# Rebalancing work between engines: initialisation of the K one-rows, statistics placement, and the FFN's normalisation, residual add, output evacuation and first GELU

A Trainium2 kernel in raw Bass, reviewed for correctness before it was run.

## The reference

~~~python
import numpy as np
import jax
import jax.numpy as jnp
def _softmax(x, axis=-1):
    return jax.nn.softmax(x, axis=axis)
def _gelu(x):
    return jax.nn.gelu(x, approximate=True)
def _silu(x):
    return jax.nn.silu(x)
def _sigmoid(x):
    return jax.nn.sigmoid(x)
def _layernorm(x, axis=-1, eps=1e-05):
    m = jnp.mean(x, axis=axis, keepdims=True)
    v = jnp.var(x, axis=axis, keepdims=True)
    return (x - m) / jnp.sqrt(v + eps)
def _scatter_add(tgt, idx, src, axis=0):
    return tgt.at[idx].add(src)
def _segment_sum(src, seg, n):
    return jax.ops.segment_sum(src, seg, n)
kernel_name = 'mk_seq_preln_d1_jaxref_r8_f7b0b5'
def setup_inputs(seed: int=0):
    np.random.seed(seed)
    _w = jnp.asarray
    def _L0_attn_setup():
        import jax, jax.numpy as jnp
        import numpy as np
        import math
        DIM, NHEAD, WINDOW = (128, 16, 128)
        DK = DIM // NHEAD
        key = jax.random.key(seed)
        k1, k2, k3 = jax.random.split(key, 3)
        x = jax.random.normal(k1, (4, 256, DIM), dtype=jnp.float32)
        w_qkv = jax.random.normal(k2, (3 * DIM, DIM), dtype=jnp.float32) * (1.0 / math.sqrt(DIM))
        w_proj = jax.random.normal(k3, (DIM, DIM), dtype=jnp.float32) * (1.0 / math.sqrt(DIM))
        return {'x': x, 'w_qkv': w_qkv, 'w_proj': w_proj}
    _L0_attn_in = _L0_attn_setup()
    def _L0_ffn_setup():
        import jax, jax.numpy as jnp
        import numpy as np
        TOPK = 8
        BN_EPS = 1e-05
        key = jax.random.key(seed)
        ks = jax.random.split(key, 5)
        b, n, d = (2, 128, 128)
        h, nk, kd = (8, 32, 128)
        ne = nk * nk
        scale = 0.02
        return {'inputs': jax.random.normal(ks[0], (b, n, d), jnp.float32), 'gamma': jnp.ones((d,), jnp.float32), 'beta': jnp.zeros((d,), jnp.float32), 'w_q': jax.random.normal(ks[1], (2 * h * kd, d), jnp.float32) * scale, 'keys': jax.random.normal(ks[2], (h, nk, 2, kd), jnp.float32) * scale, 'key_in': jax.random.normal(ks[3], (ne, d), jnp.float32) * scale, 'key_out': jax.random.normal(ks[4], (ne, d), jnp.float32) * scale}
    _L0_ffn_in = _L0_ffn_setup()
    _d = {'L0_attn_x': _L0_attn_in['x'], 'L0_attn_w_qkv': _L0_attn_in['w_qkv'], 'L0_attn_w_proj': _L0_attn_in['w_proj'], 'L0_ffn_gamma': _L0_ffn_in['gamma'], 'L0_ffn_beta': _L0_ffn_in['beta'], 'L0_ffn_w_q': _L0_ffn_in['w_q'], 'L0_ffn_keys': _L0_ffn_in['keys'], 'L0_ffn_key_in': _L0_ffn_in['key_in'], 'L0_ffn_key_out': _L0_ffn_in['key_out']}
    _x0 = _d['L0_attn_x']
    _d['L0_attn_x'] = jax.random.normal(jax.random.fold_in(jax.random.key(seed), 1), (16, 512, 128), dtype=_x0.dtype)
    del _x0
    return _d
def reference(L0_attn_x, L0_attn_w_qkv, L0_attn_w_proj, L0_ffn_gamma, L0_ffn_beta, L0_ffn_w_q, L0_ffn_keys, L0_ffn_key_in, L0_ffn_key_out):
    def _L0_attn_ref(x, w_qkv, w_proj):
        import jax, jax.numpy as jnp
        import numpy as np
        import math
        DIM, NHEAD, WINDOW = (128, 16, 128)
        DK = DIM // NHEAD
        B, T, C = x.shape
        qkv = jnp.einsum('btc,oc->bto', x, w_qkv)
        q, k, v = jnp.split(qkv, 3, axis=-1)
        def heads(t):
            return t.reshape(B, T, NHEAD, DK).transpose(0, 2, 1, 3)
        q, k, v = (heads(q), heads(k), heads(v))
        attn = jnp.einsum('bhqd,bhkd->bhqk', q, k) / math.sqrt(DK)
        idx = jnp.arange(T)
        mask = jnp.abs(idx[None, :] - idx[:, None]) > WINDOW
        attn = jnp.where(mask[None, None], -1000000000.0, attn)
        p = jax.nn.softmax(attn, axis=-1)
        out = jnp.einsum('bhqk,bhkd->bhqd', p, v)
        out = out.transpose(0, 2, 1, 3).reshape(B, T, C)
        return jnp.einsum('btc,oc->bto', out, w_proj)
    def _L0_ffn_ref(inputs, gamma, beta, w_q, keys, key_in, key_out):
        import jax, jax.numpy as jnp
        import numpy as np
        TOPK = 8
        BN_EPS = 1e-05
        b, n, d = inputs.shape
        h, nk, _, kd = keys.shape
        k = TOPK
        x = inputs.reshape(b * n, d)
        mu = jnp.mean(x, axis=0)
        var = jnp.mean(jnp.square(x - mu), axis=0)
        xn = (x - mu) * jax.lax.rsqrt(var + BN_EPS) * gamma + beta
        q = (xn @ w_q.T).reshape(b, n, 2, h, kd).transpose(2, 0, 1, 3, 4)
        sim = jnp.einsum('pbnhd,hkpd->pbnhk', q, keys)
        s, i = jax.lax.top_k(sim, k)
        sx, sy = (s[0], s[1])
        ix, iy = (i[0], i[1])
        all_scores = (sx[..., :, None] + sy[..., None, :]).reshape(b, n, h, k * k)
        all_idx = (ix[..., :, None] * nk + iy[..., None, :]).reshape(b, n, h, k * k)
        scores, pk = jax.lax.top_k(all_scores, k)
        idx = jnp.take_along_axis(all_idx, pk, axis=-1)
        w_down = key_in[idx]
        w_up = key_out[idx]
        o = jnp.einsum('bnd,bnhkd->bnhk', inputs, w_down)
        o = jax.nn.gelu(o, approximate=False) * jax.nn.softmax(scores, axis=-1)
        return jnp.einsum('bnhk,bnhkd->bnd', o, w_up)
    x = L0_attn_x
    x = x + _L0_attn_ref(_layernorm(x, axis=-1), L0_attn_w_qkv, L0_attn_w_proj)
    x = x + _L0_ffn_ref(_layernorm(x, axis=-1), L0_ffn_gamma, L0_ffn_beta, L0_ffn_w_q, L0_ffn_keys, L0_ffn_key_in, L0_ffn_key_out)
    return x
_drawn_inputs = setup_inputs
def setup_inputs(seed=0):
    import zlib
    import numpy as np
    out = dict(_drawn_inputs(seed))
    spreads = {'L0_ffn_gamma': (1.0, 0.6), 'L0_ffn_beta': (0.0, 0.8)}
    factors = {'L0_ffn_w_q': 8.0, 'L0_ffn_keys': 8.0, 'L0_ffn_key_in': 8.0, 'L0_ffn_key_out': 8.0}
    for name, (base, spread) in spreads.items():
        noise = np.random.default_rng([zlib.crc32(name.encode()), seed]).standard_normal(out[name].shape)
        drawn = base * np.exp(spread * noise) if base else spread * noise
        out[name] = jnp.asarray(drawn.astype(out[name].dtype))
    for name, factor in factors.items():
        out[name] = (out[name] * factor).astype(out[name].dtype)
    return out
~~~

## The kernel before

This version passed the check below.

Parts that the change does not touch are left out, as marked.

~~~python
from contextlib import ExitStack
import concourse.bass as bass
from concourse import mybir
F32 = mybir.dt.float32
BF16 = mybir.dt.bfloat16
ACT = mybir.ActivationFunctionType
ALU = mybir.AluOpType
AX = mybir.AxisListType
P = 128
SEQS = 16
T = 512
TILES = T // P
H = 16
DK = P // H
EPS = 1e-5
TERMS = 9
KQ = TERMS * DK
SHIFT = 3
SLOT_V, SLOT_PT = 32, 1280
def attention(nc, ctx, x, w_qkvT, w_projT, identb, band, w_q, keysT, idf, bnst, KM, extra, x1_out, x2T_out):
    def sb(name, shape, dt=F32):
        return ctx.enter_context(nc.sbuf_tensor(name, shape, dt))
    def ps(name, shape, dt=F32):
        return ctx.enter_context(nc.psum_tensor(name, shape, dt))
    def sem(name):
        return ctx.enter_context(nc.semaphore(name))
# ... lines 27 to 29 left out
    q_parts = nc.dram_tensor("q_parts", (3, P, T), BF16, kind="Internal").ap()
    k_parts = nc.dram_tensor("k_parts", (3, P, T), BF16, kind="Internal").ap()
    m_parts = nc.dram_tensor("m_parts", (3, H, T), BF16, kind="Internal").ap()
    wq = sb("wq", [P, 3 * P])
    wp = sb("wp", [P, P])
    WQF = sb("WQF", [P, 2 * FH, P])
    KT = sb("KT", [P, 2 * FH * NK])
# ... lines 37 to 51 left out
    Q = [sb(f"Q{b}", [P, H, T], BF16) for b in range(2)]
    K = [sb(f"K{b}", [P, H, T], BF16) for b in range(2)]
    V = [sb(f"V{b}", [P, TILES, H, SLOT_V]) for b in range(2)]
# ... lines 55 to 57 left out
    PT = sb("PT", [P, 8, SLOT_PT])
    U = [sb(f"U{b}", [P, 4, T]) for b in range(2)]
    rec = sb("rec", [P, TILES, H])
    A = sb("A", [P, TILES, P])
    AT = sb("AT", [P, T])
# ... lines 63 to 67 left out
    X2 = sb("X2", [P, TILES, P])
    X2T = sb("X2T", [P, T])
    SX = ps("SX", [P, 2, 256])
    SY = ps("SY", [P, 2, 512])
    TX = ps("TX", [P, 2, 256])
    TY = ps("TY", [P, 2, 512])
    PV = ps("PV", [P, T])
    MB = ps("MB", [P, TILES, P])
    names = ("passed wrote_m memory km_p km_r consts ones ve_r rs_r xload xn_r xnT_p xnT_r q_p q1 q_r q2 q3 k_p k1 k_r k2 k3 v_p v_r "
             "wrote_q wrote_k back0 back1 sx sy sx_u sy_u tx ty tx_u ty_u masked pvm pv_u "
             "mt_p m1 m_r m2 m3 mrow att_p att_u at_p at_u pj_p x1_r te_r trs_r x2_r x2T_p x2T_r bn_r "
             "xres_l st_x1 st_x2 dv1 dv2 dv3 dv4 dv5 bn_all").split()
    S = {n: sem("a_" + n) for n in names}
    def steps(eng, do):
        for t in (-1, 0, 1):
            do(t, t)
        with eng.Fori(0, 6) as i:
            do(i * 2 + 2, 2)
            do(i * 2 + 3, 3)
# ... lines 87 to 90 left out
    SHARED = [(1, "mt1", -1, "m_r", 2, 2), (3, "att0", -2, "att_u", 4, 1), (4, "xnT", 1, "xnT_r", 1, 1),
# ... lines 92 to 94 left out
    ORDER = [n for _, n, *_ in SHARED]
# ... lines 96 to 110 left out
    def _(sp):
        sp.dma_start(xin[0][:, :, :], xs[0]).then_inc(S["xload"], 16)
        for dst, src in ((wq[:, :], w_qkvT), (wp[:, :], w_projT), (idb[:, :], identb), (bandb[:, :], band)):
            sp.dma_start(dst, src).then_inc(S["consts"], 16)
        for dst, src in extra[:1]:
            sp.dma_start(dst, src).then_inc(S["consts"], 16)
        sp.wait_ge(S["xload"], 16)
        sp.dma_start(xin[1][:, :, :], xs[1]).then_inc(S["xload"], 16)
        sp.wait_ge(S["xload"], 32)
        for dst, src in [(WQF[:, :, :], w_q.rearrange("(g k) d -> k g d", k=P)), (KT[:, :], keysT)] + extra[1:]:
            sp.dma_start(dst, src).then_inc(S["memory"], 16)
        def back(t, half_, b):
            hs = slice(8 * half_, 8 * half_ + 8)
# ... lines 124 to 131 left out
        def shift_rows(t, half_, b):
            hs = slice(8 * half_, 8 * half_ + 8)
            sp.dma_start(m_parts[:, hs, :].rearrange("r h n -> h r n"), mp[:, :, :]).then_inc(S["wrote_m"], 16)
            await_(sp, S["wrote_m"], 16 * (2 * t + half_ + 1))
            sp.dma_start(Q[b][KQ:KQ + 3, hs, :], m_parts[:, hs, :]).then_inc(S["mrow"], 16)
        def step(t, c):
# ... lines 138 to 144 left out
            if 0 <= c + 1 < SEQS:
                await_(sp, S["q3"], t + 2)
                if c >= 0:
                    await_(sp, S["back0"], 16 * 12 * (t + 1))
                    await_(sp, S["back1"], 16 * 12 * (t + 1))
                sp.dma_start(q_parts.rearrange("a p n -> p a n"), qp[:, :, :]).then_inc(S["wrote_q"], 16)
                await_(sp, S["k3"], t + 2)
                sp.dma_start(k_parts.rearrange("a p n -> p a n"), kp[:, :, :]).then_inc(S["wrote_k"], 16)
                await_(sp, S["wrote_q"], 16 * (t + 2))
                await_(sp, S["wrote_k"], 16 * (t + 2))
                if c - 1 >= 0:
                    await_(sp, S["ty"], (t - 1) * H + 8)
                if c >= 0 and c + 2 < SEQS:
                    sp.dma_start(xin[c % 2][:, :, :], one(xs, t + 2)).then_inc(S["xload"], 16)
                back(t + 1, 0, (c + 1) % 2)
            if 0 <= c < SEQS:
                await_(sp, S["m3"], t * 2 + 1)
                shift_rows(t, 0, c % 2)
            if 0 <= c - 2 < SEQS:
                await_(sp, S["x1_r"], t - 1)
                sp.dma_start(one(x1s, t - 2), X1[:, :, :]).then_inc(S["st_x1"], 16)
                await_(sp, S["x2T_r"], t - 1)
                sp.dma_start(one(x2Ts, t - 2), X2T[:, :]).then_inc(S["st_x2"], 16)
            if 0 <= c + 1 < SEQS:
                if c - 1 >= 0:
# ... lines 170 to 173 left out
        await_(sp, S["st_x2"], 16 * SEQS)
    @block.gpsimd
    def _(pool):
        nc.gpsimd.memset(half[:, :], -0.5).then_inc(S["ones"], 1)
        for b in range(2):
            nc.gpsimd.memset(V[b][:, :, :, :], 0.0).then_inc(S["ones"], 1)
        pool.wait_ge(S["ones"], 3)
        nc.gpsimd.memset(K[0][64:P, :, :], 1.0).then_inc(S["ones"], 1)
        nc.gpsimd.memset(K[1][64:P, :, :], 1.0).then_inc(S["ones"], 1)
        pool.wait_ge(S["ones"], 5)
        for b in range(2):
            nc.gpsimd.memset(V[b][:, :, :, DK:DK + 1], 1.0).then_inc(S["ones"], 1)
        def mask(out, pairs, stop_low):
            s = 1 if stop_low else -1
            nc.gpsimd
            return nc.gpsimd.affine_select(out=out, in_=out, compare_op=ALU.is_ge, fill=0.0, base=0,
                                           pattern=([[0, 2]] if pairs else []) + [[s, P]], channel_multiplier=-s)
        def step(t, c):
            for h in range(H):
                if h == 1 and 0 <= c + 1 < SEQS:
                    pool.wait_ge(S["ve_r"], t + 2)
                    nc.gpsimd.tensor_tensor(rs[:, :], ve[:, :], half[:, :], ALU.pow).then_inc(S["rs_r"], 1)
                if 0 <= c - 1 < SEQS:
                    pt = PT[:, h % 8, :]
                    y = pt[:, 512:1280].rearrange("p (j n) -> p j n", j=2)
                    await_(pool, S["tx_u"], (t - 1) * H + h + 1)
                    mask(pt[:, 128:256], False, False).then_inc(S["masked"], 1)
                    mask(pt[:, 256:384], False, True).then_inc(S["masked"], 1)
                    await_(pool, S["ty_u"], (t - 1) * H + h + 1)
                    mask(y[:, :, 0:128], True, True).then_inc(S["masked"], 1)
                    mask(y[:, :, 256:384], True, False).then_inc(S["masked"], 1)
                if h == 13 and 0 <= c - 2 < SEQS:
                    pool.wait_ge(S["te_r"], t - 1)
                    nc.gpsimd.tensor_tensor(trs[:, :], te[:, :], half[:, :], ALU.pow).then_inc(S["trs_r"], 1)
        steps(pool, step)
    @block.scalar
    def _(act):
        act.wait_ge(S["ones"], 7)
        def step(t, c):
            b = c % 2
            for h in range(H):
                if h == 1 and 0 <= c - 1 < SEQS:
                    shift(t - 1, 2)
                if h == 9 and 0 <= c < SEQS:
                    shift(t, 1)
                if h == 4 and 0 <= c + 1 < SEQS:
                    act.wait_ge(S["xnT_p"], t + 2)
                    if c - 1 >= 0:
                        act.wait_ge(S["v_p"], t)
                    nc.scalar.copy(xnT[1 - b][:, :].rearrange("p (i n) -> p i n", n=P), MB[:, :, :]).then_inc(S["xnT_r"], 1)
                for hh, nm, src, dst, r, sc in ((5, "q", MB, qp, rq, DK ** -0.5), (6, "k", MB, kp, rk, 1.0)):
                    if h == hh and 0 <= c + 1 < SEQS:
# ... lines 226 to 229 left out
                    if h == hh + 1 and 0 <= c + 1 < SEQS:
                        act.wait_ge(S[nm + "_r"], t + 2)
                        nc.scalar.copy(dst[:, 1, :], r[:, :]).then_inc(S[nm + "2"], 1)
                if h == 8 and c == -1:
                    act.wait_ge(S["km_p"], 1)
                    nc.scalar.copy(KM[:, :], MB[:, :, :].rearrange("p i n -> p (i n)")).then_inc(S["km_r"], 1)
                if h == 13 and 0 <= c < SEQS:
                    act.wait_ge(S["v_p"], t + 1)
                    if c >= 2:
                        act.wait_ge(S["pvm"], (t - 1) * 4)
                    nc.scalar.copy(V[b][:, :, :, 0:DK], MB[:, :, :].rearrange("p i (h d) -> p i h d", d=DK)).then_inc(S["v_r"], 1)
                for g, (sl, ds_) in enumerate(((6, 1), (10, 1), (14, 1), (2, 2))):
                    if h == sl and 0 <= c - ds_ < SEQS:
                        act.wait_ge(S["pvm"], (t - ds_) * 4 + g + 1)
                        if c - ds_ >= 2:
                            act.wait_ge(S["att_p"], (t - ds_ - 1) * 4)
                        nc.scalar.copy(U[(c - ds_) % 2][:, g, :], PV[:, :]).then_inc(S["pv_u"], 1)
                if h == 11 and 0 <= c - 2 < SEQS:
                    act.wait_ge(S["at_p"], t - 1)
                    nc.scalar.copy(AT[:, :].rearrange("p (i n) -> p i n", n=P), MB[:, :, :]).then_inc(S["at_u"], 1)
                if h == 15 and 0 <= c - 2 < SEQS:
                    act.wait_ge(S["x2T_p"], t - 1)
                    if c - 2 >= 1:
                        act.wait_ge(S["st_x2"], 16 * (t - 2))
                        act.wait_ge(S["bn_r"], t - 2)
                    nc.scalar.copy(X2T[:, :].rearrange("p (i n) -> p i n", n=P), MB[:, :, :]).then_inc(S["x2T_r"], 1)
                if 0 <= c - 1 < SEQS:
                    pt = PT[:, h % 8, :]
# ... lines 258 to 266 left out
        def shift(s, nth):
            act.wait_ge(S["mt_p"], s * 2 + nth)
            prev = (s * 2 + nth - 1)
            if not isinstance(prev, int) or prev >= 1:
                act.wait_ge(S["mrow"], prev * 16)
            nc.scalar.mul(mp[:, 0, :].rearrange("p (i n) -> p i n", n=P), MB[0:8, :, :], -1.0).then_inc(S["m1"], 1)
            act.wait_ge(S["m_r"], s * 2 + nth)
            nc.scalar.copy(mp[:, 1, :], rm[:, :]).then_inc(S["m2"], 1)
        steps(act, step)
    @block.vector
    def _(dve):
        def stats(part, s, src, a6, av, ae, s1, s2, to):
# ... lines 279 to 285 left out
            dve.wait_ge(s2, (s + 1) * TILES)
            nc.vector.tensor_scalar(ae[:, :], av[:, :, 1], EPS, None, ALU.add).then_inc(to, 1)
        def norm(src, av, r, dst, to):
            for i in range(TILES):
                o = nc.vector.tensor_scalar(dst[:, i, :], src[:, i, :], av[:, i, 0:1], r[:, i:i + 1], ALU.subtract, ALU.mult)
            o.then_inc(to, 1)
        def shift(s, nth):
            dve.wait_ge(S["m1"], s * 2 + nth)
            nc.vector.scalar_tensor_tensor(out=rm[:, :].rearrange("p (i n) -> p i n", n=P), in0=MB[0:8, :, :], scalar=-1.0,
                                           in1=mp[:, 0, :].rearrange("p (i n) -> p i n", n=P), op0=ALU.mult, op1=ALU.subtract).then_inc(S["m_r"], 1)
            dve.wait_ge(S["m2"], s * 2 + nth)
            nc.vector.tensor_tensor(mp[:, 2, :], rm[:, :], mp[:, 1, :], ALU.subtract).then_inc(S["m3"], 1)
        def step(t, c):
            b = c % 2
            for h in range(H):
# ... lines 301 to 314 left out
                if h == 0 and 0 <= c + 1 < SEQS:
                    dve.wait_ge(S["xload"], 16 * (t + 2))
                    stats(0, t + 1, xin[1 - b], st6, mv, ve, S["dv1"], S["dv2"], S["ve_r"])
                if h == 1 and 0 <= c + 1 < SEQS:
                    stats(1, t + 1, xin[1 - b], st6, mv, ve, S["dv1"], S["dv2"], S["ve_r"])
                if h == 3 and 0 <= c + 1 < SEQS:
                    dve.wait_ge(S["rs_r"], t + 2)
                    if c >= 0:
                        dve.wait_ge(S["xnT_p"], t + 1)
                    norm(xin[1 - b], mv, rs, xn, S["xn_r"])
                for hh, nm, dst, r, sc in ((5, "q", qp, rq, DK ** -0.5), (6, "k", kp, rk, 1.0)):
                    if h == hh and 0 <= c + 1 < SEQS:
                        dve.wait_ge(S[nm + "1"], t + 2)
                        nc.vector.scalar_tensor_tensor(out=r[:, :].rearrange("p (i n) -> p i n", n=P), in0=MB[:, :, :], scalar=sc,
                                                       in1=dst[:, 0, :].rearrange("p (i n) -> p i n", n=P),
                                                       op0=ALU.mult, op1=ALU.subtract).then_inc(S[nm + "_r"], 1)
                    if h == hh + 1 and 0 <= c + 1 < SEQS:
                        dve.wait_ge(S[nm + "2"], t + 2)
                        nc.vector.tensor_tensor(dst[:, 2, :], r[:, :], dst[:, 1, :], ALU.subtract).then_inc(S[nm + "3"], 1)
                for i, sl in enumerate((3, 7, 8, 10)):
                    if h == sl and 0 <= c - 2 < SEQS:
# ... lines 336 to 340 left out
                        nc.vector.tensor_tensor(A[:, i, :].rearrange("p (h d) -> p h d", d=DK), hv[:, :, 0:DK],
                                                rec[:, i, :].unsqueeze(2).broadcast_to([P, H, DK]), ALU.mult).then_inc(S["att_u"], 1)
                if h == 12 and 0 <= c - 2 < SEQS:
                    dve.wait_ge(S["pj_p"], t - 1)
                    dve.wait_ge(S["xres_l"], 16 * (t - 1))
                    if c - 2 >= 1:
                        dve.wait_ge(S["st_x1"], 16 * (t - 2))
                    nc.vector.tensor_tensor(X1[:, :, :], MB[:, :, :], xres[:, :, :], ALU.add).then_inc(S["x1_r"], 1)
                    dve.wait_ge(S["x1_r"], t - 1)
                    stats(0, t - 2, X1, t6, tv, te, S["dv4"], S["dv5"], S["te_r"])
                if h == 13 and 0 <= c - 2 < SEQS:
                    stats(1, t - 2, X1, t6, tv, te, S["dv4"], S["dv5"], S["te_r"])
                if h == 14 and 0 <= c - 2 < SEQS:
                    dve.wait_ge(S["trs_r"], t - 1)
                    norm(X1, tv, trs, X2, S["x2_r"])
            if 0 <= c - 2 < SEQS:
                dve.wait_ge(S["x2T_r"], t - 1)
                nc.vector.bn_stats(bnst[:, t - 2, :] if isinstance(t, int) else bnst[:, bass.ds(t - 2, 1), :].rearrange("p o n -> p (o n)"), X2T[:, :]).then_inc(S["bn_r"], 1)
        steps(dve, step)
    @block.tensor
    def _(pe):
        pe.wait_ge(S["consts"], 80)
        pe.wait_ge(S["ones"], 7)
        HI, LO = bandb[:, 0:P], bandb[:, P:2 * P]
        def scores(t, c, h):
            b, n = c % 2, t * H + h + 1
            if h == 0:
                pe.wait_ge(S["back0"], 192 * (t + 1))
            if h == 8:
                pe.wait_ge(S["back1"], 192 * (t + 1))
            def tile(out, i, k0, k1, clear=True):
                pe.matmul(out, Q[b][0:KQ, h, i * P:(i + 1) * P], K[b][0:KQ, h, k0 * P:k1 * P],
                          start=clear, stop=False, skip_group_check=True)
# ... lines 374 to 387 left out
        def scoresT(t, c, h):
            s = t - 1
            b, n = (c - 1) % 2, s * H + h + 1
            R = KQ + SHIFT
            if h == 0:
                pe.wait_ge(S["mrow"], 32 * s + 16)
            if h == 8:
                pe.wait_ge(S["mrow"], 32 * s + 32)
            def tile(out, j, q0, q1):
                return pe.matmul(out[:, 0:(q1 - q0) * P], K[b][0:R, h, j * P:(j + 1) * P], Q[b][0:R, h, q0 * P:q1 * P],
                                 start=True, stop=True, skip_group_check=True)
# ... lines 399 to 406 left out
        SPAN = [(0, 0, 2), (512, 0, 3), (896, 1, 4), (256, 2, 4)]
        def values(s, c, g):
            b = c % 2
            pe.wait_ge(S["masked"], (s * H + 4 * g + 4) * 4)
            if g == 0:
                pe.wait_ge(S["v_r"], s + 1)
            if c > 0 or g > 0:
                pe.wait_ge(S["pv_u"], s * 4 + g)
# ... lines 415 to 420 left out
        def step(t, c):
            b = c % 2
            for h in range(H):
# ... lines 424 to 437 left out
                if h == 4 and 0 <= c + 1 < SEQS:
                    bank_free(pe, "xnT", t, c)
                    pe.wait_ge(S["xn_r"], t + 2)
                    for i in range(TILES):
                        o = pe.transpose(MB[:, i, :], xn[:, i, :], idf[:, :])
                    o.then_inc(S["xnT_p"], 1)
                if h == 5 and 0 <= c + 1 < SEQS:
                    bank_free(pe, "q", t, c)
                    pe.wait_ge(S["xnT_r"], t + 2)
                    pe.matmul(MB[:, :, :], wq[:, 0:P], xnT[1 - b][:, :], start=True, stop=True).then_inc(S["q_p"], 1)
                if h == 6 and 0 <= c + 1 < SEQS:
                    bank_free(pe, "k", t, c)
                    pe.matmul(MB[:, :, :], wq[:, P:2 * P], xnT[1 - b][:, :], start=True, stop=True).then_inc(S["k_p"], 1)
                if h == 8 and c == -1:
                    pe.wait_ge(S["memory"], 16 * (2 + len(extra) - 1))
                    pe.wait_ge(S["k_r"], 1)
                    mb = MB[:, :, :].rearrange("p i n -> p (i n)")
                    for g in range(2 * FH):
                        o = pe.matmul(mb[:, g * NK:(g + 1) * NK], WQF[:, g, :], KT[:, g * NK:(g + 1) * NK], start=True, stop=True)
                    o.then_inc(S["km_p"], 1)
                    pe.wait_ge(S["km_r"], 1)
                if h == 13 and 0 <= c < SEQS:
                    bank_free(pe, "v", t, c)
                    for i in range(TILES):
                        o = pe.matmul(MB[:, i, :], xnT[b][:, i * P:(i + 1) * P], wq[:, 2 * P:3 * P], start=True, stop=True)
                    o.then_inc(S["v_p"], 1)
                for i, sl in enumerate((3, 7, 8, 10)):
                    if h == sl and 0 <= c - 2 < SEQS:
# ... lines 466 to 492 left out
GROUPS = 16
GT = 4
GN = GT * P
FH = 8
NK = 32
NE = NK * NK
BLK = NE // P
TOPK = 8
CAND = 20
VSUM = (4,)
RING = 8
PARTS = ((0, 1), (2, 3), (4,), (5,), (), (), (6,), (7,))
OSLOT = [(1, 2), (1, 3), (1, 4), (1, 5), (1, 6), (1, 7), (2, 0), (2, 1)]
LEAD = 4
def ffn(nc, ctx, x1, x2T, KM, key_in, key_out, gb, ident, bnst, out):
    def sb(name, shape, dt=F32):
        return ctx.enter_context(nc.sbuf_tensor(name, shape, dt))
    def ps(name, shape, dt=F32):
        return ctx.enter_context(nc.psum_tensor(name, shape, dt))
    def sem(name):
        return ctx.enter_context(nc.semaphore(name))
# ... lines 514 to 523 left out
    BNT = [sb(f"BNT{b}", [P, GN]) for b in range(2)]
    GE = [sb(f"GE{b}", [P, BLK, GN]) for b in range(2)]
    OUT = [sb(f"OUT{b}", [P, GT, P]) for b in range(2)]
    SIM = [sb(f"SIM{b}", [P, 2, FH, NK]) for b in range(4)]
    M8 = [sb(f"M8{b}", [P, 2, FH, TOPK]) for b in range(2)]
    CD = sb("CD", [P, FH, CAND])
    TOP = [sb(f"TOP{b}", [P, FH, TOPK]) for b in range(2)]
    D8 = sb("D8", [P, FH, TOPK])
    E8 = sb("E8", [P, FH, TOPK])
    Z = sb("Z", [P, FH])
    LZ = sb("LZ", [P, FH])
    NB = [sb(f"NB{b}", [P, FH]) for b in range(2)]
    SUM = [sb(f"SUM{b}", [P, NE]) for b in range(RING)]
    W = [sb(f"W{b}", [P, NE]) for b in range(RING)]
    CT = [sb(f"CT{b}", [P, BLK, P]) for b in range(2)]
    WT = [ps(f"WT{b}", [P, BLK, P]) for b in range(2)]
    PSIM = ps("PSIM", [P, 2 * FH * NK])
    PO = [ps(f"PO{b}", [P, GN]) for b in range(2)]
    POUT = ps("POUT", [P, 512])
    names = ("passed half stat var pow coef x1l x2l bnt sim_p sim psum vsum e masked turned ct outp outs o_p o_r ge stored "
             "m8 cd top d8 e8 z lz nb").split()
    S = {n: sem("f_" + n) for n in names}
    def steps(eng, do):
        do(0, 0, True)
        do(1, 1, True)
        with eng.Fori(1, GROUPS // 2 - 1) as i:
            do(i * 2, 0, True)
            do(i * 2 + 1, 1, True)
# ... lines 552 to 563 left out
    def _(sp):
        sp.dma_start(X2T[0][:, :], x2Tg[0]).then_inc(S["x2l"], 16)
        sp.dma_start(X1[0][:, :, :], x1g[0]).then_inc(S["x1l"], 16)
        def group(g, b, more):
            if more:
                await_(sp, S["x2l"], (g + 1) * 16)
                await_(sp, S["x1l"], (g + 1) * 16)
                await_(sp, S["outs"], g * GT)
                sp.dma_start(X2T[1 - b][:, :], x2Tg[g + 1]).then_inc(S["x2l"], 16)
                sp.dma_start(X1[1 - b][:, :, :], x1g[g + 1]).then_inc(S["x1l"], 16)
            await_(sp, S["outs"], (g + 1) * GT)
            sp.dma_start(outg[g], OUT[b][:, :, :]).then_inc(S["stored"], 16)
            await_(sp, S["stored"], (g + 1) * 16)
        steps(sp, group)
    def pair_sums(eng, j, h, q):
        sx = SIM[q][:, 0, h, :].unsqueeze(2).broadcast_to([P, NK, NK])
        sy = SIM[q][:, 1, h, :].unsqueeze(1).broadcast_to([P, NK, NK])
        return eng.tensor_tensor(SUM[h % RING][:, :].rearrange("p (i j) -> p i j", i=NK), sx, sy, ALU.add)
    def sum_buffer_free(eng, j, h):
        wait_pos(eng, S["masked"], j * FH + h - RING + 1)
    @block.gpsimd
    def _(pool):
        nc.gpsimd.memset(hb[:, :], -0.5).then_inc(S["half"], 1)
        pool.wait_ge(S["half"], 1)
        pool.wait_ge(S["var"], 1)
        nc.gpsimd.tensor_tensor(rb[:, :], vb[:, :], hb[:, :], ALU.pow).then_inc(S["pow"], 1)
        def group(g, b, more):
            for k in range(GT):
                j = g * GT + k
                pool.wait_ge(S["sim"], j + 1)
                for h in range(FH):
                    if h in VSUM:
                        continue
                    sum_buffer_free(pool, j, h)
                    pair_sums(nc.gpsimd, j, h, k).then_inc(S["psum"], 1)
        steps(pool, group)
    @block.scalar
    def _(act):
        def sim_copy(j, q):
            act.wait_ge(S["sim_p"], j + 1)
            nc.scalar.copy(SIM[q][:, :, :, :].rearrange("p a h k -> p (a h k)"), PSIM[:, :]).then_inc(S["sim"], 1)
        def gelus(g, b):
            act.wait_ge(S["o_r"], (g + 1) * BLK)
            for e in range(0, BLK, 4):
                o = GE[b][:, e:e + 4, :].rearrange("p e n -> p (e n)")
                nc.scalar.activation(o, o, ACT.Gelu).then_inc(S["ge"], 1)
            nc.scalar.preload_act_table_set("natural_log_exp_and_others")
        def o_copy(g, b, e):
            act.wait_ge(S["o_p"], g * BLK + e + 1)
            nc.scalar.copy(GE[b][:, e, :], PO[e % 2][:, :]).then_inc(S["o_r"], 1)
        for e in range(BLK):
            o_copy(0, 0, e)
        gelus(0, 0)
        sim_copy(0, 0)
        sim_copy(1, 1)
        def small_exp(j):
            act.wait_ge(S["d8"], j + 1)
            nc.scalar.activation(E8[:, :, :].rearrange("p h k -> p (h k)"), D8[:, :, :].rearrange("p h k -> p (h k)"), ACT.Exp).then_inc(S["e8"], 1)
        def small_ln(j):
            act.wait_ge(S["z"], j + 1)
# ... lines 624 to 626 left out
        def group(g, b, more):
            for k in range(GT):
                j = g * GT + k
                q = k % 2
                nxt = more or k < GT - 1
                for h in range(FH):
                    if h == 0:
                        act.wait_ge(S["nb"], j + 1)
                    if h == 1 + LEAD and (more or k < 2):
                        wait_pos(act, S["psum"], (j - 1) * (FH - len(VSUM)))
                        wait_pos(act, S["vsum"], (j - 1) * len(VSUM))
                        sim_copy(j + 2, (k + 2) % 4)
                    then = divmod(k * FH + h - LEAD, FH)
                    if then in OSLOT and more:
                        o_copy(g + 1, 1 - b, OSLOT.index(then))
                    if h in VSUM:
                        act.wait_ge(S["vsum"], j * len(VSUM) + VSUM.index(h) + 1)
                    else:
                        act.wait_ge(S["psum"], j * (FH - len(VSUM)) + sum(1 for e in range(h) if e not in VSUM) + 1)
                    wait_pos(act, S["turned"], j * FH + h - RING + 1)
                    nc.scalar.activation(W[h % RING][:, :], SUM[h % RING][:, :], ACT.Exp, bias=NB[q][:, h:h + 1]).then_inc(S["e"], 1)
                    if h == 6 and nxt:
                        small_exp(j + 1)
                    if h == 7 and nxt:
                        small_ln(j + 1)
                    if h == 7 and k == 2 and more:
                        gelus(g + 1, 1 - b)
        steps(act, group)
    @block.vector
    def _(dve):
        nc.vector.bn_aggr(mvb[:, :], bnst[:, :, :].rearrange("p s n -> p (s n)")).then_inc(S["stat"], 1)
        dve.wait_ge(S["stat"], 1)
        nc.vector.tensor_scalar(vb[:, :], mvb[:, 1:2], EPS, None, ALU.add).then_inc(S["var"], 1)
        dve.wait_ge(S["pow"], 1)
        nc.vector.tensor_tensor(ab[:, 0:1], rb[:, :], gb[:, 0:1], ALU.mult).then_inc(S["coef"], 1)
        dve.wait_ge(S["coef"], 1)
        nc.vector.tensor_tensor(mvb[:, 1:2], mvb[:, 0:1], ab[:, 0:1], ALU.mult).then_inc(S["coef"], 1)
        dve.wait_ge(S["coef"], 2)
        nc.vector.tensor_tensor(ab[:, 1:2], gb[:, 1:2], mvb[:, 1:2], ALU.subtract).then_inc(S["coef"], 1)
        dve.wait_ge(S["coef"], 3)
        def bnt(g, b):
            dve.wait_ge(S["x2l"], (g + 1) * 16)
            nc.vector.tensor_scalar(BNT[b][:, :], X2T[b][:, :], ab[:, 0:1], ab[:, 1:2], ALU.mult, ALU.add).then_inc(S["bnt"], 1)
        def choose(part, j, r, q):
            if part == 0:
                await_(dve, S["sim"], j + 1)
            if part < 4:
                for e in range(4 * part, 4 * part + 4):
                    o = nc.vector.max(M8[q][:, e // FH, e % FH, :], SIM[r][:, e // FH, e % FH, :])
                if part == 3:
                    o.then_inc(S["m8"], 1)
            if part == 4:
# ... lines 679 to 682 left out
                nc.vector.tensor_tensor(CD[:, :, 12:16].rearrange("p h (a b) -> p h a b", a=2),
                                        x[:, :, 2:4].unsqueeze(3).broadcast_to([P, FH, 2, 2]),
                                        y[:, :, 0:2].unsqueeze(2).broadcast_to([P, FH, 2, 2]), ALU.add)
                nc.vector.tensor_tensor(CD[:, :, 16:20], x[:, :, 4:8], y[:, :, 0:1].broadcast_to([P, FH, 4]), ALU.add).then_inc(S["cd"], 1)
            if part == 5:
                await_(dve, S["cd"], j + 1)
# ... lines 689 to 693 left out
            if part == 6:
                dve.wait_ge(S["e8"], j + 1)
                nc.vector.tensor_reduce(Z[:, :], E8[:, :, :], AX.X, ALU.add).then_inc(S["z"], 1)
            if part == 7:
                dve.wait_ge(S["lz"], j + 1)
                nc.vector.scalar_tensor_tensor(out=NB[q][:, :], in0=LZ[:, :], scalar=-1.0, in1=TOP[q][:, :, 0], op0=ALU.mult, op1=ALU.subtract).then_inc(S["nb"], 1)
        bnt(0, 0)
        for part in range(8):
            choose(part, 0, 0, 0)
        def experts(j, g, b, k):
            dve.wait_ge(S["turned"], (j + 1) * FH)
            dve.wait_ge(S["ge"], (g + 1) * 2)
            wait_pos(dve, S["outp"], j - 1)
            nc.vector.tensor_tensor(CT[k % 2][:, :, :], WT[k % 2][:, :, :], GE[b][:, :, k * P:(k + 1) * P], ALU.mult).then_inc(S["ct"], 1)
        def finish(j, g, b, k):
            dve.wait_ge(S["outp"], j + 1)
            dve.wait_ge(S["x1l"], (g + 1) * 16)
            wait_pos(dve, S["stored"], (g - 1) * 16)
            nc.vector.tensor_tensor(OUT[b][:, k, :], POUT[:, (k % 4) * P:(k % 4 + 1) * P], X1[b][:, k, :], ALU.add).then_inc(S["outs"], 1)
        def group(g, b, more):
            for k in range(GT):
                j = g * GT + k
                q = k % 2
                prev = (j - 1, g, b, k - 1) if k else (j - 1, g - 1, 1 - b, GT - 1)
                real = not (isinstance(j, int) and j == 0)
                for h in range(FH):
                    if more or k < GT - 1:
                        for part in PARTS[h]:
                            choose(part, j + 1, (k + 1) % 4, 1 - q)
                    if h == 1 and k == 1 and more:
                        bnt(g + 1, 1 - b)
                    if h == 1 and real:
                        experts(*prev)
                    if h == 6 and real:
                        finish(*prev)
                    if h + 2 in VSUM:
                        sum_buffer_free(dve, j, h + 2)
                        pair_sums(nc.vector, j, h + 2, k).then_inc(S["vsum"], 1)
                    dve.wait_ge(S["e"], j * FH + h + 1)
                    nc.vector.scalar_tensor_tensor(out=W[h % RING][:, :], in0=SUM[h % RING][:, :], scalar=TOP[q][:, h, TOPK - 1:TOPK],
                                                   in1=W[h % RING][:, :], op0=ALU.is_ge, op1=ALU.mult).then_inc(S["masked"], 1)
        steps(dve, group)
        last = (GROUPS * GT - 1, GROUPS - 1, 1, GT - 1)
        experts(*last)
        finish(*last)
    @block.tensor
    def _(pe):
        def similar(j, g, b, k):
            pe.wait_ge(S["bnt"], g + 1)
            wait_pos(pe, S["sim"], j)
            pe.matmul(PSIM[:, :], BNT[b][:, k * P:(k + 1) * P], KM[:, :], start=True, stop=True).then_inc(S["sim_p"], 1)
        def o_block(g, b, e):
            pe.wait_ge(S["x2l"], (g + 1) * 16)
            wait_pos(pe, S["o_r"], g * BLK + e - 1)
            pe.matmul(PO[e % 2][:, :], key_in[:, e * P:(e + 1) * P], X2T[b][:, :], start=True, stop=True).then_inc(S["o_p"], 1)
        for e in range(BLK):
            o_block(0, 0, e)
        similar(0, 0, 0, 0)
        similar(1, 0, 0, 1)
        def outputs(j, k):
            pe.wait_ge(S["ct"], j + 1)
            wait_pos(pe, S["outs"], j - 3)
            for e in range(BLK):
                o = pe.matmul(POUT[:, (k % 4) * P:(k % 4 + 1) * P], CT[k % 2][:, e, :], key_out[:, e, :], start=(e == 0), stop=(e == BLK - 1))
            o.then_inc(S["outp"], 1)
        def group(g, b, more):
            for k in range(GT):
                j = g * GT + k
                real = not (isinstance(j, int) and j == 0)
                for h in range(FH):
                    if h == 1 and (more or k < 2):
                        if k < 2:
                            similar(j + 2, g, b, k + 2)
                        else:
                            similar(j + 2, g + 1, 1 - b, k - 2)
                    if (k, h) in OSLOT and more:
                        o_block(g + 1, 1 - b, OSLOT.index((k, h)))
                    if h == 3 and real:
                        outputs(j - 1, (k - 1) % GT)
                    pe.wait_ge(S["masked"], j * FH + h + 1)
                    if h == 0:
                        wait_pos(pe, S["ct"], j - 1)
                    for e in range(BLK):
                        o = pe.matmul(WT[k % 2][:, e, :], W[h % RING][:, e * P:(e + 1) * P], ident[:, :], is_transpose=True,
                                      start=(h == 0 and e % 4 == 0), stop=(h == FH - 1), skip_group_check=True)
                    o.then_inc(S["turned"], 1)
        steps(pe, group)
        outputs(GROUPS * GT - 1, GT - 1)
def program(nc, x, w_qkvT, w_projT, ident, identb, band, w_q, keysT, key_inT, key_out, gb, out):
    x1 = nc.dram_tensor("x1", (SEQS * T, P), F32, kind="Internal").ap()
    x2T = nc.dram_tensor("x2T", (P, SEQS * T), F32, kind="Internal").ap()
    with ExitStack() as both:
        def sb(name, shape):
            return both.enter_context(nc.sbuf_tensor(name, shape, F32))
        idf = sb("idf", [P, P])
        KI = sb("KI", [P, NE])
        KO = sb("KO", [P, BLK, P])
        KM = sb("KM", [P, 2 * FH * NK])
        GB = sb("GB", [P, 2])
# ... lines 793 to 798 left out
def kernel(L0_attn_x, L0_attn_w_qkv, L0_attn_w_proj, L0_ffn_gamma, L0_ffn_beta, L0_ffn_w_q, L0_ffn_keys,
# ... lines 800 to 822 left out
    args = {name: nc.dram_tensor("in_" + name, a.shape, mybir.dt.from_np(a.dtype), kind="ExternalInput").ap()
            for name, a in arrays.items()}
    out = nc.dram_tensor("out_0", (SEQS * T, P), F32, kind="ExternalOutput").ap()
# ... lines 826 to 829 left out
~~~

## The change

The change takes load off the busiest engines in both phases. In attention, the constant one-rows of `K` move from GpSimd to the Vector engine as a packed fp32 memset, and the second layernorm's two statistics parts run together. In the FFN, `bnt` and `finish` move to the Scalar engine and the residual `X1` is added through the PE as an identity matmul into a single `POUT`. The first group's GELU reads PSUM directly, and the slots for the small softmax steps, PSIM copies, GELUs and the Vector pair sum are shifted to shorten stalls.

~~~diff
--- before.py
+++ after.py
@@ -1,5 +1,6 @@
 from contextlib import ExitStack
+import numpy as np
 import concourse.bass as bass
 from concourse import mybir
 F32 = mybir.dt.float32
 BF16 = mybir.dt.bfloat16
@@ -15,8 +16,9 @@
 EPS = 1e-5
 TERMS = 9
 KQ = TERMS * DK
 SHIFT = 3
+TWO_ONES = float(np.array([0x3F803F80], np.uint32).view(np.float32)[0])
 SLOT_V, SLOT_PT = 32, 1280
 def attention(nc, ctx, x, w_qkvT, w_projT, identb, band, w_q, keysT, idf, bnst, KM, extra, x1_out, x2T_out):
     def sb(name, shape, dt=F32):
         return ctx.enter_context(nc.sbuf_tensor(name, shape, dt))
@@ -72,9 +74,9 @@
     TX = ps("TX", [P, 2, 256])
     TY = ps("TY", [P, 2, 512])
     PV = ps("PV", [P, T])
     MB = ps("MB", [P, TILES, P])
-    names = ("passed wrote_m memory km_p km_r consts ones ve_r rs_r xload xn_r xnT_p xnT_r q_p q1 q_r q2 q3 k_p k1 k_r k2 k3 v_p v_r "
+    names = ("passed wrote_m memory km_p km_r consts ones kones ve_r rs_r xload xn_r xnT_p xnT_r q_p q1 q_r q2 q3 k_p k1 k_r k2 k3 v_p v_r "
              "wrote_q wrote_k back0 back1 sx sy sx_u sy_u tx ty tx_u ty_u masked pvm pv_u "
              "mt_p m1 m_r m2 m3 mrow att_p att_u at_p at_u pj_p x1_r te_r trs_r x2_r x2T_p x2T_r bn_r "
              "xres_l st_x1 st_x2 dv1 dv2 dv3 dv4 dv5 bn_all").split()
     S = {n: sem("a_" + n) for n in names}
@@ -155,8 +157,10 @@
                 if c - 1 >= 0:
                     await_(sp, S["ty"], (t - 1) * H + 8)
                 if c >= 0 and c + 2 < SEQS:
                     sp.dma_start(xin[c % 2][:, :, :], one(xs, t + 2)).then_inc(S["xload"], 16)
+                if c <= 0:
+                    sp.wait_ge(S["kones"], c + 2)
                 back(t + 1, 0, (c + 1) % 2)
             if 0 <= c < SEQS:
                 await_(sp, S["m3"], t * 2 + 1)
                 shift_rows(t, 0, c % 2)
@@ -177,11 +181,8 @@
         nc.gpsimd.memset(half[:, :], -0.5).then_inc(S["ones"], 1)
         for b in range(2):
             nc.gpsimd.memset(V[b][:, :, :, :], 0.0).then_inc(S["ones"], 1)
         pool.wait_ge(S["ones"], 3)
-        nc.gpsimd.memset(K[0][64:P, :, :], 1.0).then_inc(S["ones"], 1)
-        nc.gpsimd.memset(K[1][64:P, :, :], 1.0).then_inc(S["ones"], 1)
-        pool.wait_ge(S["ones"], 5)
         for b in range(2):
             nc.gpsimd.memset(V[b][:, :, :, DK:DK + 1], 1.0).then_inc(S["ones"], 1)
         def mask(out, pairs, stop_low):
             s = 1 if stop_low else -1
@@ -207,9 +208,9 @@
                     nc.gpsimd.tensor_tensor(trs[:, :], te[:, :], half[:, :], ALU.pow).then_inc(S["trs_r"], 1)
         steps(pool, step)
     @block.scalar
     def _(act):
-        act.wait_ge(S["ones"], 7)
+        act.wait_ge(S["ones"], 5)
         def step(t, c):
             b = c % 2
             for h in range(H):
                 if h == 1 and 0 <= c - 1 < SEQS:
@@ -321,8 +322,11 @@
                     dve.wait_ge(S["rs_r"], t + 2)
                     if c >= 0:
                         dve.wait_ge(S["xnT_p"], t + 1)
                     norm(xin[1 - b], mv, rs, xn, S["xn_r"])
+                if c == -1 and h in (4, 7):
+                    both = K[0 if h == 4 else 1][64:P, :, :].rearrange("p h n -> p (h n)").bitcast(F32)
+                    nc.vector.memset(both, TWO_ONES).then_inc(S["kones"], 1)
                 for hh, nm, dst, r, sc in ((5, "q", qp, rq, DK ** -0.5), (6, "k", kp, rk, 1.0)):
                     if h == hh and 0 <= c + 1 < SEQS:
                         dve.wait_ge(S[nm + "1"], t + 2)
                         nc.vector.scalar_tensor_tensor(out=r[:, :].rearrange("p (i n) -> p i n", n=P), in0=MB[:, :, :], scalar=sc,
@@ -345,11 +349,11 @@
                     dve.wait_ge(S["xres_l"], 16 * (t - 1))
                     if c - 2 >= 1:
                         dve.wait_ge(S["st_x1"], 16 * (t - 2))
                     nc.vector.tensor_tensor(X1[:, :, :], MB[:, :, :], xres[:, :, :], ALU.add).then_inc(S["x1_r"], 1)
+                if h == 13 and 0 <= c - 2 < SEQS:
                     dve.wait_ge(S["x1_r"], t - 1)
                     stats(0, t - 2, X1, t6, tv, te, S["dv4"], S["dv5"], S["te_r"])
-                if h == 13 and 0 <= c - 2 < SEQS:
                     stats(1, t - 2, X1, t6, tv, te, S["dv4"], S["dv5"], S["te_r"])
                 if h == 14 and 0 <= c - 2 < SEQS:
                     dve.wait_ge(S["trs_r"], t - 1)
                     norm(X1, tv, trs, X2, S["x2_r"])
@@ -359,9 +363,9 @@
         steps(dve, step)
     @block.tensor
     def _(pe):
         pe.wait_ge(S["consts"], 80)
-        pe.wait_ge(S["ones"], 7)
+        pe.wait_ge(S["ones"], 5)
         HI, LO = bandb[:, 0:P], bandb[:, P:2 * P]
         def scores(t, c, h):
             b, n = c % 2, t * H + h + 1
             if h == 0:
@@ -500,11 +504,11 @@
 TOPK = 8
 CAND = 20
 VSUM = (4,)
 RING = 8
-PARTS = ((0, 1), (2, 3), (4,), (5,), (), (), (6,), (7,))
+PARTS = ((0, 1), (2, 3), (4,), (5,), (), (6,), (7,), ())
 OSLOT = [(1, 2), (1, 3), (1, 4), (1, 5), (1, 6), (1, 7), (2, 0), (2, 1)]
-LEAD = 4
+LEAD = 5
 def ffn(nc, ctx, x1, x2T, KM, key_in, key_out, gb, ident, bnst, out):
     def sb(name, shape, dt=F32):
         return ctx.enter_context(nc.sbuf_tensor(name, shape, dt))
     def ps(name, shape, dt=F32):
@@ -538,9 +542,9 @@
     CT = [sb(f"CT{b}", [P, BLK, P]) for b in range(2)]
     WT = [ps(f"WT{b}", [P, BLK, P]) for b in range(2)]
     PSIM = ps("PSIM", [P, 2 * FH * NK])
     PO = [ps(f"PO{b}", [P, GN]) for b in range(2)]
-    POUT = ps("POUT", [P, 512])
+    POUT = ps("POUT", [P, P])
     names = ("passed half stat var pow coef x1l x2l bnt sim_p sim psum vsum e masked turned ct outp outs o_p o_r ge stored "
              "m8 cd top d8 e8 z lz nb").split()
     S = {n: sem("f_" + n) for n in names}
     def steps(eng, do):
@@ -610,12 +614,24 @@
             nc.scalar.preload_act_table_set("natural_log_exp_and_others")
         def o_copy(g, b, e):
             act.wait_ge(S["o_p"], g * BLK + e + 1)
             nc.scalar.copy(GE[b][:, e, :], PO[e % 2][:, :]).then_inc(S["o_r"], 1)
+        def bnt(g, b):
+            act.wait_ge(S["x2l"], (g + 1) * 16)
+            nc.scalar.activation(BNT[b][:, :], X2T[b][:, :], ACT.Identity, scale=ab[:, 0:1], bias=ab[:, 1:2]).then_inc(S["bnt"], 1)
+        def finish(j, g, b, k):
+            act.wait_ge(S["outp"], j + 1)
+            wait_pos(act, S["stored"], (g - 1) * 16)
+            nc.scalar.copy(OUT[b][:, k, :], POUT[:, :]).then_inc(S["outs"], 1)
+        nc.scalar.preload_act_table_set("gelu_and_others")
         for e in range(BLK):
-            o_copy(0, 0, e)
-        gelus(0, 0)
-        sim_copy(0, 0)
+            if e == 4:
+                sim_copy(0, 0)
+            act.wait_ge(S["o_p"], e + 1)
+            nc.scalar.activation(GE[0][:, e, :], PO[e % 2][:, :], ACT.Gelu).then_inc(S["o_r"], 1)
+        act.wait_ge(S["o_r"], BLK)
+        act.sem_inc(S["ge"], 2)
+        nc.scalar.preload_act_table_set("natural_log_exp_and_others")
         sim_copy(1, 1)
         def small_exp(j):
             act.wait_ge(S["d8"], j + 1)
             nc.scalar.activation(E8[:, :, :].rearrange("p h k -> p (h k)"), D8[:, :, :].rearrange("p h k -> p (h k)"), ACT.Exp).then_inc(S["e8"], 1)
@@ -631,8 +647,12 @@
                 nxt = more or k < GT - 1
                 for h in range(FH):
                     if h == 0:
                         act.wait_ge(S["nb"], j + 1)
+                    if h == 5 and k == 1 and more:
+                        bnt(g + 1, 1 - b)
+                    if h == 1 and not (isinstance(j, int) and j < 2):
+                        finish(j - 2, *((g, b, k - 2) if k >= 2 else (g - 1, 1 - b, k + 2)))
                     if h == 1 + LEAD and (more or k < 2):
                         wait_pos(act, S["psum"], (j - 1) * (FH - len(VSUM)))
                         wait_pos(act, S["vsum"], (j - 1) * len(VSUM))
                         sim_copy(j + 2, (k + 2) % 4)
@@ -648,11 +668,13 @@
                     if h == 6 and nxt:
                         small_exp(j + 1)
                     if h == 7 and nxt:
                         small_ln(j + 1)
-                    if h == 7 and k == 2 and more:
+                    if h == 3 and k == 3 and more:
                         gelus(g + 1, 1 - b)
         steps(act, group)
+        for k in (GT - 2, GT - 1):
+            finish((GROUPS - 1) * GT + k, GROUPS - 1, 1, k)
     @block.vector
     def _(dve):
         nc.vector.bn_aggr(mvb[:, :], bnst[:, :, :].rearrange("p s n -> p (s n)")).then_inc(S["stat"], 1)
         dve.wait_ge(S["stat"], 1)
@@ -663,11 +685,8 @@
         nc.vector.tensor_tensor(mvb[:, 1:2], mvb[:, 0:1], ab[:, 0:1], ALU.mult).then_inc(S["coef"], 1)
         dve.wait_ge(S["coef"], 2)
         nc.vector.tensor_tensor(ab[:, 1:2], gb[:, 1:2], mvb[:, 1:2], ALU.subtract).then_inc(S["coef"], 1)
         dve.wait_ge(S["coef"], 3)
-        def bnt(g, b):
-            dve.wait_ge(S["x2l"], (g + 1) * 16)
-            nc.vector.tensor_scalar(BNT[b][:, :], X2T[b][:, :], ab[:, 0:1], ab[:, 1:2], ALU.mult, ALU.add).then_inc(S["bnt"], 1)
         def choose(part, j, r, q):
             if part == 0:
                 await_(dve, S["sim"], j + 1)
             if part < 4:
@@ -696,21 +715,17 @@
                 nc.vector.tensor_reduce(Z[:, :], E8[:, :, :], AX.X, ALU.add).then_inc(S["z"], 1)
             if part == 7:
                 dve.wait_ge(S["lz"], j + 1)
                 nc.vector.scalar_tensor_tensor(out=NB[q][:, :], in0=LZ[:, :], scalar=-1.0, in1=TOP[q][:, :, 0], op0=ALU.mult, op1=ALU.subtract).then_inc(S["nb"], 1)
-        bnt(0, 0)
+        dve.wait_ge(S["x2l"], 16)
+        nc.vector.tensor_scalar(BNT[0][:, :], X2T[0][:, :], ab[:, 0:1], ab[:, 1:2], ALU.mult, ALU.add).then_inc(S["bnt"], 1)
         for part in range(8):
             choose(part, 0, 0, 0)
         def experts(j, g, b, k):
             dve.wait_ge(S["turned"], (j + 1) * FH)
             dve.wait_ge(S["ge"], (g + 1) * 2)
             wait_pos(dve, S["outp"], j - 1)
             nc.vector.tensor_tensor(CT[k % 2][:, :, :], WT[k % 2][:, :, :], GE[b][:, :, k * P:(k + 1) * P], ALU.mult).then_inc(S["ct"], 1)
-        def finish(j, g, b, k):
-            dve.wait_ge(S["outp"], j + 1)
-            dve.wait_ge(S["x1l"], (g + 1) * 16)
-            wait_pos(dve, S["stored"], (g - 1) * 16)
-            nc.vector.tensor_tensor(OUT[b][:, k, :], POUT[:, (k % 4) * P:(k % 4 + 1) * P], X1[b][:, k, :], ALU.add).then_inc(S["outs"], 1)
         def group(g, b, more):
             for k in range(GT):
                 j = g * GT + k
                 q = k % 2
@@ -719,24 +734,18 @@
                 for h in range(FH):
                     if more or k < GT - 1:
                         for part in PARTS[h]:
                             choose(part, j + 1, (k + 1) % 4, 1 - q)
-                    if h == 1 and k == 1 and more:
-                        bnt(g + 1, 1 - b)
                     if h == 1 and real:
                         experts(*prev)
-                    if h == 6 and real:
-                        finish(*prev)
-                    if h + 2 in VSUM:
-                        sum_buffer_free(dve, j, h + 2)
-                        pair_sums(nc.vector, j, h + 2, k).then_inc(S["vsum"], 1)
+                    if h + 4 in VSUM:
+                        sum_buffer_free(dve, j, h + 4)
+                        pair_sums(nc.vector, j, h + 4, k).then_inc(S["vsum"], 1)
                     dve.wait_ge(S["e"], j * FH + h + 1)
                     nc.vector.scalar_tensor_tensor(out=W[h % RING][:, :], in0=SUM[h % RING][:, :], scalar=TOP[q][:, h, TOPK - 1:TOPK],
                                                    in1=W[h % RING][:, :], op0=ALU.is_ge, op1=ALU.mult).then_inc(S["masked"], 1)
         steps(dve, group)
-        last = (GROUPS * GT - 1, GROUPS - 1, 1, GT - 1)
-        experts(*last)
-        finish(*last)
+        experts(GROUPS * GT - 1, GROUPS - 1, 1, GT - 1)
     @block.tensor
     def _(pe):
         def similar(j, g, b, k):
             pe.wait_ge(S["bnt"], g + 1)
@@ -746,16 +755,20 @@
             pe.wait_ge(S["x2l"], (g + 1) * 16)
             wait_pos(pe, S["o_r"], g * BLK + e - 1)
             pe.matmul(PO[e % 2][:, :], key_in[:, e * P:(e + 1) * P], X2T[b][:, :], start=True, stop=True).then_inc(S["o_p"], 1)
         for e in range(BLK):
+            if e == 4:
+                similar(0, 0, 0, 0)
             o_block(0, 0, e)
-        similar(0, 0, 0, 0)
         similar(1, 0, 0, 1)
-        def outputs(j, k):
+        def outputs(j, g, b, k):
+            po = POUT[:, :]
+            pe.wait_ge(S["x1l"], (g + 1) * 16)
+            wait_pos(pe, S["outs"], j)
+            pe.matmul(po, ident[:, :], X1[b][:, k, :], start=True, stop=False)
             pe.wait_ge(S["ct"], j + 1)
-            wait_pos(pe, S["outs"], j - 3)
             for e in range(BLK):
-                o = pe.matmul(POUT[:, (k % 4) * P:(k % 4 + 1) * P], CT[k % 2][:, e, :], key_out[:, e, :], start=(e == 0), stop=(e == BLK - 1))
+                o = pe.matmul(po, CT[k % 2][:, e, :], key_out[:, e, :], start=False, stop=(e == BLK - 1))
             o.then_inc(S["outp"], 1)
         def group(g, b, more):
             for k in range(GT):
                 j = g * GT + k
@@ -768,18 +781,18 @@
                             similar(j + 2, g + 1, 1 - b, k - 2)
                     if (k, h) in OSLOT and more:
                         o_block(g + 1, 1 - b, OSLOT.index((k, h)))
                     if h == 3 and real:
-                        outputs(j - 1, (k - 1) % GT)
+                        outputs(j - 1, *((g, b, k - 1) if k else (g - 1, 1 - b, GT - 1)))
                     pe.wait_ge(S["masked"], j * FH + h + 1)
                     if h == 0:
                         wait_pos(pe, S["ct"], j - 1)
                     for e in range(BLK):
                         o = pe.matmul(WT[k % 2][:, e, :], W[h % RING][:, e * P:(e + 1) * P], ident[:, :], is_transpose=True,
                                       start=(h == 0 and e % 4 == 0), stop=(h == FH - 1), skip_group_check=True)
                     o.then_inc(S["turned"], 1)
         steps(pe, group)
-        outputs(GROUPS * GT - 1, GT - 1)
+        outputs(GROUPS * GT - 1, GROUPS - 1, 1, GT - 1)
 def program(nc, x, w_qkvT, w_projT, ident, identb, band, w_q, keysT, key_inT, key_out, gb, out):
     x1 = nc.dram_tensor("x1", (SEQS * T, P), F32, kind="Internal").ap()
     x2T = nc.dram_tensor("x2T", (P, SEQS * T), F32, kind="Internal").ap()
     with ExitStack() as both:
~~~

## The check

The check is the build for the chip, then a run in the instruction-level simulator with its race detector on. The run must end, and the outputs must be finite and agree with the reference within bounds. The ways it can end:

A. it passes
B. a data race: two accesses to the same memory (SBUF, PSUM or DRAM) that nothing orders, a PSUM bank conflict among them
C. a semaphore race: a wait that different increments can meet, or an increment or clear that is not ordered with a wait and can change what the wait sees
D. deadlock or hang: instructions wait on each other for ever, whether the build finds the cycle, the simulator stops, or the run times out
E. NaN or inf turns up in an output or on the way
F. wrong values: finite, but they differ from the reference by more than the check allows
G. a read of memory that was never written or still holds another tile's data, or an access out of bounds
H. the build refuses the kernel: no space, an operand or instruction that the hardware rules do not allow, or a check of the builder such as low-precision accumulation
I. the chip stops the program with an error

## The review, before the run

**K one-rows.** `TWO_ONES` is 0x3F803F80, two bf16 ones, and it is exact as an fp32 immediate. The view is [64, 4096] fp32 from partition 64.
- The rows overlap 64..71, which `back` later overwrites. SP runs `sp.wait_ge(S["kones"], c + 2)` before `back(t + 1, 0, …)`, giving 1 for `K[0]` and 2 for `K[1]`. The half-1 `back` follows in SP order.
- PE reads rows 72..74 only after `back0`/`mrow`, whose DMAs SP issues after that wait.
- The DVE memsets at h 4 and 7 of c = -1 wait on nothing, so no cycle forms.
- `ones` now totals 1+2+2 = 5, and both shown waits were lowered to 5.

**Stats move.** Both parts run at h 13 behind `x1_r`. Pool already waited for `te_r` at h 13, so its dependency is unchanged.

**POUT, single buffer.** `outputs(j)` waits `outs >= j`, so tiles 0..j-1 are evacuated before `start=True`.
- At PE (J,3) this needs `finish(J-2)`, which ACT runs at (J,1). That in turn needs `outp >= J-1` from PE (J-1,3). There is no cycle.
- The accumulation group is one start, eight `start=False` and a stop on the last, alone in its bank. WT 4 + PSIM 1 + PO 2 + POUT 1 gives 8 banks.
- The Trainium skill's PSUM page says a starting matmul clears the bits of its whole bank, and nothing else lives in this one.

**X1, X2T, OUT.** X1 is read by PE behind `x1l >= (g+1)*16`. SP overwrites it after `outs >= g*GT`, which follows `outp`, which follows the identity matmul.
- X2T's new ACT reader at (1,5) of the previous group precedes the `outs` value that frees the buffer.
- OUT still waits `stored >= (g-1)*16`.
- The `finish` indices for k = 0..3 give (g-1,2), (g-1,3), (g,0), (g,1). The tail does tiles 62 and 63, so `outs` reaches 64.

**BNT.** ACT reads `ab` after waiting on `nb`, which DVE raises after `coef` 3.
- `bnt` has two incrementers, but DVE's is first: PE waits for it before `similar(0)`, and ACT waits on that `sim_p`.
- BNT's old readers were drained by `sim_copy`, which waits on `sim_p`.
- Identity with per-partition scale and bias is the same affine map.

**Prologue.** PE inserts `similar(0)` before block 4, and ACT inserts `sim_copy(0)` before its fifth GELU. `o_block(4)` needs `o_r >= 3`, which ACT reaches before that copy.
- `similar(1)` needs `sim >= 1`.
- `act.sem_inc(S["ge"], 2)` follows `act.wait_ge(S["o_r"], BLK)`, so it publishes completed data. The value 2 matches the two increments of a later `gelus`.

**Shifted slots, the likeliest place for a hang.**
- DVE (j,5) waits `e8`, raised by ACT (j,6). ACT there needs `d8` from DVE (j,3) and `sim_p` from PE (j,1), hence `masked` (j,0). All are earlier.
- DVE (j,6) waits `lz` from ACT (j,7), which needs `z` from DVE (j,5). ACT's W slot at h 7 needs only `turned >= 8j`.
- With `LEAD` = 5 the o_copies fall at (1,7) and (2,0)..(2,6).
- PE (1,4) waits for ACT (1,7), and PE (2,1) waits for ACT (2,4). ACT (2,4) needs block 5 from PE (1,7), which waits for ACT (2,2). The chain always moves backward.
- `gelus` at (3,3) comes after the last copy at (2,6). Its first reader is `experts` at k = 1 of the next group.
- PE (1,2) and ACT (1,5) wait for `x2l` of g+1. SP issues that load after `outs = 4g` at ACT (1,1). This is a possible stall, not a cycle.

**Small buffers.** The DVE pair sum at h 0 writes `SUM[4]` after its own mask of (j-1,4), which waited for ACT's exp. E8, Z and LZ reuse is covered by `z`, `lz` and `nb`. NB is rewritten after the previous same-parity tile's `e` waits.

**Numerics.** Only summation order and one rounding change.

**Least trust.** The DVE/ACT/PE waiting ring with `LEAD` = 5 and the earlier `choose` parts deserves the least trust. Builder acceptance of `.bitcast(F32)` and `sem_inc` comes next.

Chances: A 86%, B 4%, C 2%, D 3%, E 0.5%, F 1.5%, G 1%, H 1.5%, I 0.5%.

Forecast: A

## The result

The version passed the check.

## Which parts matter

Each of these was run through the same check:

- the change without its part at lines 159 to 325 (from `back(t + 1, 0, (c + 1) % 2)`) of the kernel before: passed the check
- the change without its part at lines 614 to 655 (from `for e in range(BLK):`) of the kernel before: deadlocked ("DeadlockException: Deadlock detected! / simulate(): machine quiescent with 15 timeline(s) still parked — deadlock: /   core 0 I-6010: parked on SemWait { wait: SyncWait { sync_type: semaphore, id: 186, ant_name: Some("f_outs"), wait_mode: sem_ge_imm, wait_value: Some(4), wait_reg: None }, receive_overhead_ns: 0 }")
- the change without its part at lines 667 to 731 (from `def bnt(g, b):`) of the kernel before: was refused by the build ("IndexError: slice (Some(128), Some(256), None) for dimension 1 is out of range [0, 128] for [128, 128] /   line 757, in _: steps(dve, group) /   line 551, in steps: do(0, 0, True)")

## Why

**Outcome.** The full change passed. The runs with a part left out show which parts must go together. The orderings below are read from the code.

**POUT and the residual.** `POUT` shrinks from four slots to one, and PE starts each tile with `pe.matmul(po, ident[:, :], X1[b][:, k, :], start=True, stop=False)`.
- `wait_pos(pe, S["outs"], j)` lets it overwrite only after ACT has copied out tiles 0..j-1.
- PE runs `outputs(j - 1)` at (j,3) and needs `finish(j - 2)`, which ACT runs at (j,1). That needs `outputs(j - 2)` at PE (j-1,3). Each link points to earlier work.
- Keeping the old `j - 3` would let PE's closing `outputs` of tile 63 overwrite tile 62 before ACT's tail has copied it (not run). Inside the loop, `finish(j - 2)` at ACT (j,1) also stands ahead of the exp of (j,2), whose `masked` PE has waited for before (j,3).
- WT takes 4 banks, PSIM 1 and PO 2, so POUT has the eighth to itself. By the Trainium skill's page "PSUM — Partial Sum Buffer", a starting matmul clears the bits of its whole bank, so this isolation matters.

**The FFN parts depend on each other.** Without the part from `def bnt(g, b):`, DVE keeps its `finish`, which slices `(k % 4) * P`. That asks for columns 128 to 256 of a [128, 128] tensor, and the build refused it.

Without the ACT part, no printed instruction raises `outs`.
- In SP's code order, group 0 first asks for 0. It then reaches `await_(sp, S["outs"], (g + 1) * GT)`, which asks for 4.
- PE asks for 4 only at tile 4, after smaller values it could not pass. The parked wait for 4 therefore fits SP; this is inferred, since the message names no engine.
- This is a missing incrementer, not a cycle.
- By the code, PE would also stop at group 0, k = 2, h = 1, where `similar` needs `bnt >= 2`. The other parked timelines are not printed.

**Group-0 GELU.** GELU now reads PSUM and raises `o_r` eight times, as the copies did, so later `o_r` counts still hold. `act.sem_inc(S["ge"], 2)` is not attached to an activation, but `act.wait_ge(S["o_r"], BLK)` comes first and those increments are. Dropping that wait could let `ge` rise before the GELUs have finished (not run), though `experts` also waits for `turned`, which follows ACT's later exps.

**LEAD = 5.** The o_copies fall from (1,7) to (2,6).
- `gelus` at (3,3) follows the last of them. Placed at (2,3), ACT would wait for an `o_r` count that its own later copies raise (not run).
- PE (2,1) waits for the copy of block 5 at ACT (2,4). That needs PE (1,7), which waits for ACT (2,2). No link returns to PE (2,1).
- DVE takes Z at (j,5) and waits for `small_exp` at ACT (j,6). ACT there needs, among other things, `sim_p` from PE (j,1), which stands behind `masked` of (j,0), earlier on DVE.

**GE and BNT reuse.** From group 1 on, before ACT's first o_copy of a group at (1,7), `finish` at (1,1) has waited for `outp` of the previous group's last tile. That implies `ct`, so the last `experts` reader of that GE buffer is done. BNT's old readers were drained by earlier `sim_copy` waits on `sim_p`.

**K one-rows.** SP waits for `kones` 1 and then 2 before `back` writes K[0] and K[1]. PE's reads follow through `back0` and `mrow`. The run without the part at 159 to 325 also passed, so the rest does not depend on this move.

**Not settled.** The new PARTS, the pair-sum slot, the LEAD value and the stats move were not run alone. The deadlock run removed several ACT edits at once, and the refused build says nothing about DVE's schedule.

## On a chip

The residual `X1` now goes through an fp32 identity matmul, and nothing shown says how exactly the PE carries fp32 values; the simulator pass covers this only within the check's bounds. The skill's PSUM page says two engines on one bank and quadrant at once raise an error on the chip. By the code, the `outs` and `outp` waits keep PE and ACT apart on POUT.

## The review in hindsight

The forecast of A was right. The deciding step was placing each cross-engine wait at its (tile, head) slot, above all "At PE (J,3) this needs `finish(J-2)`, which ACT runs at (J,1)" and the LEAD = 5 chain from PE (2,1) back to ACT (2,2). It also found the two incrementers of `bnt` and showed that DVE's comes first.

One reason was incomplete. "The DVE memsets at h 4 and 7 of c = -1 wait on nothing, so no cycle forms" overlooks the in-order queue: the h 4 memset stands behind the `rs_r` wait at h 3, and the h 7 one behind the `q1`, `q2` and `k1` waits at h 5 and 6. The conclusion holds because SP already waits for `k3`, raised by DVE at h 7, before it asks for `kones`. By then both memsets have been issued.

GE reuse by the shifted o_copies was not worked out. It is closed by the `outp` wait in ACT's `finish` at (1,1).

## What to carry to other kernels

When a step moves to another engine, find every semaphore it raised and check that exactly the needed increments still exist: here, with the receiving engine's part missing, the kernel deadlocked on `outs`. When a buffer shrinks, check every remaining slice of it together with the wait that guards reuse. In a shifted schedule, give each wait a slot on both engines and follow the chain until it only reaches earlier work. Before a bare semaphore increment, look for a wait on increments attached to the producing instructions.
